# A change to a kernel

A Trainium2 kernel in raw Bass for eight cores. Each change is traced through the code before it is run; then its result is given, and at the end why.

## The inputs

From the reference program:

~~~python
kernel_name = 'mk_prb_d1_jaxref_2048_4272fd'
def setup_inputs(seed: int = 0):
    np.random.seed(seed)
    _w = jnp.asarray
    def _L0_attn_setup():
        import jax, jax.numpy as jnp
        import numpy as np
        HIDDEN = 2048
        HEADS = 16
        HEAD_DIM = HIDDEN // HEADS
        key = jax.random.key(seed)
        ks = jax.random.split(key, 9)
        B, S = (2, 2048)
        x = jax.random.normal(ks[0], (B, S, HIDDEN), dtype=jnp.float32)
        scale = 1.0 / np.sqrt(HIDDEN)
        Wq = jax.random.normal(ks[1], (HIDDEN, HIDDEN), dtype=jnp.float32) * scale
        Wk = jax.random.normal(ks[2], (HIDDEN, HIDDEN), dtype=jnp.float32) * scale
        Wv = jax.random.normal(ks[3], (HIDDEN, HIDDEN), dtype=jnp.float32) * scale
        Wo = jax.random.normal(ks[4], (HIDDEN, HIDDEN), dtype=jnp.float32) * scale
        bq = jnp.zeros((HIDDEN,), dtype=jnp.float32)
        bk = jnp.zeros((HIDDEN,), dtype=jnp.float32)
        bv = jnp.zeros((HIDDEN,), dtype=jnp.float32)
        bo = jnp.zeros((HIDDEN,), dtype=jnp.float32)
        return {'x': x, 'Wq': Wq, 'bq': bq, 'Wk': Wk, 'bk': bk, 'Wv': Wv, 'bv': bv, 'Wo': Wo, 'bo': bo}
    _L0_attn_in = _L0_attn_setup()
    def _L0_ffn_setup():
        import jax, jax.numpy as jnp
        import numpy as np
        TOP_K = 2
        EPS = 1e-06
        key = jax.random.key(seed)
        ks = jax.random.split(key, 5)
        B, S, D, E = (4, 2048, 2048, 8)
        sd = 1.0 / np.sqrt(D)
        return {'x': jax.random.normal(ks[0], (B, S, D), jnp.float32), 'router_w': jax.random.normal(ks[1], (D, E), jnp.float32) * sd, 'router_b': jnp.zeros((E,), jnp.float32), 'expert_w': jax.random.normal(ks[2], (E, D, D), jnp.float32) * sd, 'expert_b': jnp.zeros((E, D), jnp.float32), 'proj_w': jax.random.normal(ks[3], (D, D), jnp.float32) * sd, 'proj_b': jnp.zeros((D,), jnp.float32), 'norm_w': jnp.ones((D,), jnp.float32)}
    _L0_ffn_in = _L0_ffn_setup()
    _d = {
        "L0_attn_x": _L0_attn_in["x"],
        "L0_attn_Wq": _L0_attn_in["Wq"],
        "L0_attn_bq": _L0_attn_in["bq"],
        "L0_attn_Wk": _L0_attn_in["Wk"],
        "L0_attn_bk": _L0_attn_in["bk"],
        "L0_attn_Wv": _L0_attn_in["Wv"],
        "L0_attn_bv": _L0_attn_in["bv"],
        "L0_attn_Wo": _L0_attn_in["Wo"],
        "L0_attn_bo": _L0_attn_in["bo"],
        "L0_ffn_router_w": _L0_ffn_in["router_w"],
        "L0_ffn_router_b": _L0_ffn_in["router_b"],
        "L0_ffn_expert_w": _L0_ffn_in["expert_w"],
        "L0_ffn_expert_b": _L0_ffn_in["expert_b"],
        "L0_ffn_proj_w": _L0_ffn_in["proj_w"],
        "L0_ffn_proj_b": _L0_ffn_in["proj_b"],
        "L0_ffn_norm_w": _L0_ffn_in["norm_w"],
    }
    _x0 = _d["L0_attn_x"]
    _d["L0_attn_x"] = jax.random.normal(jax.random.fold_in(jax.random.key(seed), 1), (8, 2048, 2048), dtype=_x0.dtype)
    del _x0
    return _d
~~~

## The kernel

This version passes the check below. Parts that the changes do not touch are left out, as marked.

~~~python
import numpy as np
import ml_dtypes
from contextlib import ExitStack
import concourse.bass as bass
import concourse.mybir as mybir
from concourse.bass_utils import run_bass_kernel_spmd
F32 = mybir.dt.float32
BF16 = mybir.dt.bfloat16
I32 = mybir.dt.int32
AF = mybir.ActivationFunctionType
ALU = mybir.AluOpType
AX = mybir.AxisListType
PE = mybir.EngineType.PE
NEG = -1e30
S, D, NH, E, HD = 2048, 2048, 16, 8, 128
NT = S // 128
ND = D // 128
NC4 = D // 512
QSCALE = 1.0 / float(np.sqrt(HD))
EPS_LN, EPS_RMS = 1e-5, 1e-6
NS = (2 * S + E * 127) // 128
NV = NC4 * NT
NG = NV + 2 * NH * NC4
def qk_group(n):
    m = n - NV
    chunk, r = divmod(m, 16)
    return NC4 + chunk, r // 4, r % 4, chunk % 2
def by_vector(n):
    return n < NT or (n >= NV and n % 2 == 0)
def evicted(n):
    return sum(1 for m in range(n + 1) if by_vector(m) == by_vector(n))
EVICTED = [evicted(n) for n in range(NG)]
XG_AFTER = {NV + 1 + 3 * s: s for s in range(NS)}
NSTEP = NH * NT
PHASES = NC4
MOE_MM = ND + 1
WINDOWS = (60.0, 122.0, 122.0, 122.0, 30.0)
def step_weight(i):
    return 0.9 + 0.2 * (i + 1)
# ... lines 40 to 53 left out
def moe_schedule():
    out = [[[], [], []] for _ in range(NSTEP + 3)]
    for ph, (lo, hi) in enumerate(phase_steps()):
        total, places, done = NS * MOE_MM, 3 * (hi - lo), 0
        for n in range(places):
            upto = total * (n + 1) // places
            for u in range(done, upto):
                out[lo + n // 3][n % 3].append((ph * NS + u // MOE_MM, u % MOE_MM))
            done = upto
        assert done == total
    return out
MOE = moe_schedule()
NM = PHASES * NS
FIN = [[[m for m, j in part if j == MOE_MM - 1] for part in step] for step in MOE]
BEGUN, DONE = {}, {}
# ... lines 69 to 75 left out
def tgroups(g):
    return 1 if g % NT < 8 else 2
UBASE = [sum(tgroups(x) for x in range(g)) for g in range(NSTEP + 1)]
def longs(g):
    return sum(1 for x in range(g) if tgroups(x) == 2)
def build_program():
    nc = bass.Bass("TRN2", target_bir_lowering=False)
    def ext(name, shape, dt=F32):
        return nc.dram_tensor(name, shape, dt, kind="ExternalInput").ap()
    def internal(name, shape, dt):
        return nc.dram_tensor(name, shape, dt, kind="Internal").ap()
    dx = ext("x", [S, D])
# ... lines 88 to 100 left out
    dout = nc.dram_tensor("out", [S, D], F32, kind="ExternalOutput").ap()
    dxn = internal("xn_rows", [S, D], BF16)
    dtok = internal("tok", [NS * 128, 1], I32)
    dxg = internal("xg", [NS, 128, D], BF16)
    dqk = internal("qk", [2 * NH, 128, S], BF16)
    dv = internal("v", [S, D], BF16)
# ... lines 107 to 111 left out
    def sb(name, shape, dt, where=es, **kw):
        return where.enter_context(nc.sbuf_tensor(name, shape, dt, **kw))
    def ps(name, shape, dt, where):
        return where.enter_context(nc.psum_tensor(name, shape, dt))
# ... lines 116 to 126 left out
    sl2 = sb("sl2", [128, NT], I32)
    idx = sb("idx", [128, NS], I32)
    eoff = sb("eoff", [128, 40], I32)
    oht = sb("oht", [128, 40], BF16)
# ... lines 131 to 133 left out
    cor = sb("cor", [128, 2], F32)
    den2 = sb("den2", [128, 2], F32)
    rrec = sb("rrec", [128, 4], F32)
    ssq = sb("ssq", [128, 2], F32)
    lnv = sb("lnv", [128, 2], F32)
    rstd = sb("rstd", [128, 2], F32)
    bob = sb("bob", [128, D], BF16)
    es_x = ExitStack()
    xnT = sb("xnT", [128, ND * S], BF16, es_x, side="right")
    xt = [sb(f"xt{i}", [128, D], F32, es_x, side="right") for i in range(2)]
    xn = [sb(f"xn{i}", [128, D], BF16, es_x, side="right") for i in range(2)]
    bst = sb("bst", [128, 24], F32, es_x, side="right")
    mv = sb("mv", [128, 4], F32, es_x, side="right")
    rsig = sb("rsig", [128, 2], F32, es_x, side="right")
    bmu = sb("bmu", [128, 2], F32, es_x, side="right")
    s_rw = sb("s_rw", [128, ND * E], BF16, es_x, side="right")
    s_rb = sb("s_rb", [128, E], F32, es_x, side="right")
    tokc = sb("tokc_s", [128, NT], I32, es_x, side="right")
    zero = sb("zero", [128, 40], I32, es_x, side="right")
    def rt(name, n, dt=F32):
        return sb("r_" + name, [128, n], dt, es_x, side="right")
    lg, eq, cc, oh1, oh2, l2, pos = (rt(n, 128) for n in ("lg", "eq", "cc", "oh1", "oh2", "l2", "pos"))
    mx1, mx2, rr, dd, ex, den = (rt(n, NT) for n in ("mx1", "mx2", "rr", "dd", "ex", "den"))
# ... lines 157 to 160 left out
    es_s = ExitStack()
    wr = [sb(f"wr{i}", [128, ND * 512], BF16, es_s) for i in range(3)]
    gst = [sb(f"gst{i}", [128, 512], BF16, es_s) for i in range(4)]
    xgr = [sb(f"xgr{i}", [128, D], BF16, es_s) for i in range(2)]
    xgst = [sb(f"xgst{i}", [128, D], BF16, es_s) for i in range(2)]
    es_p = ExitStack()
    psT = [ps(f"psT{i}", [128, 1024], BF16, es_p) for i in range(2)]
    psR = ps("psR", [128, 512], F32, es_p)
    psG = [ps(f"psG{i}", [128, 512], F32, es_p) for i in range(5)]
    es_p.close()
    es_s.close()
    es_x.close()
    es_w = ExitStack()
    W = [sb(f"W{j}", [128, E * 512], BF16, es_w, side="right") for j in range(ND)]
    es_a = ExitStack()
    qt = [sb(f"qt{i}", [128, S], BF16, es_a) for i in range(2)]
    kt = [sb(f"kt{i}", [128, S], BF16, es_a) for i in range(2)]
    vt = [sb(f"vt{i}", [128, S], BF16, es_a) for i in range(2)]
    xgt = [sb(f"xgt{i}", [128, D], BF16, es_a) for i in range(3)]
    th = [sb(f"th{i}", [128, 512], F32, es_a) for i in range(2)]
    ys = [sb(f"ys{i}", [128, 512], BF16, es_a) for i in range(3)]
    ebs = [sb(f"ebs{i}", [128, 512], BF16, es_a) for i in range(2)]
    pr = [sb(f"pr{i}", [128, S], BF16, es_a) for i in range(2)]
    pt = [sb(f"pt{i}", [128, ND * 256], BF16, es_a) for i in range(2)]
    ot = [sb(f"ot{i}", [128, 256], BF16, es_a) for i in range(2)]
    es_q = ExitStack()
    psS = ps("psS", [128, 2048], F32, es_q)
    psP = ps("psP", [128, 1024], BF16, es_q)
    psO = ps("psO", [128, 512], F32, es_q)
    psM = [ps(f"psM{i}", [128, 512], F32, es_q) for i in range(2)]
    es_q.close()
    es_a.close()
    es_b = ExitStack()
    yb = [sb(f"yb{i}", [128, D], F32, es_b) for i in range(3)]
    es_e = ExitStack()
    y1 = [sb(f"y1{i}", [128, D], BF16, es_e) for i in range(2)]
    y2 = [sb(f"y2{i}", [128, D], BF16, es_e) for i in range(2)]
    tmp = sb("tmp", [128, D], F32, es_e)
    comb = sb("comb", [128, D], BF16, es_e)
    cT = [sb(f"cT{i}", [128, D], BF16, es_e) for i in range(2)]
    junk = sb("junk", [128, D], BF16, es_e)
    nwb = sb("nwb", [128, D], BF16, es_e)
    pbb = sb("pbb", [128, D], BF16, es_e)
    es_e.close()
    es_f = ExitStack()
    cat = [sb(f"cat{i}", [128, NH * 256], BF16, es_f) for i in range(2)]
    xf, zf = [], []
    for i in range(2):
        xf.append(sb(f"xf{i}", [128, D], F32, es_f))
        zf.append(sb(f"zf{i}", [128, D], F32, es_f))
    es_f.close()
    es_b.close()
    es_r = ExitStack()
    psC = [ps(f"psC{i}", [128, 1024], BF16, es_r) for i in range(2)]
    psE = [ps(f"psE{i}", [128, 512], F32, es_r) for i in range(6)]
    es_r.close()
    def sem(name):
        return es.enter_context(nc.semaphore(name))
    d_cb, d_c, d_rw, d_tz, d_idx = sem("d_cb"), sem("d_c"), sem("d_rw"), sem("d_tz"), sem("d_idx")
    d_w0 = [sem(f"d_w0{i}") for i in range(4)]
    d_x = [sem(f"d_x{i}") for i in range(2)]
    d_wr = [sem(f"d_wr{i}") for i in range(3)]
    d_xgr = [sem(f"d_xgr{i}") for i in range(2)]
    d_po, d_pw = sem("d_po"), sem("d_pw")
    d_W = [sem(f"d_W{j}") for j in range(ND)]
    d_q = [sem(f"d_q{i}") for i in range(2)]
    d_k = [sem(f"d_k{i}") for i in range(2)]
    d_v = [sem(f"d_v{i}") for i in range(2)]
    d_xgt = [sem(f"d_xgt{i}") for i in range(3)]
    d_eb = [sem(f"d_eb{i}") for i in range(2)]
    d_y1 = [sem(f"d_y1{i}") for i in range(2)]
    d_y2 = [sem(f"d_y2{i}") for i in range(2)]
    d_yb = [sem(f"d_yb{i}") for i in range(3)]
    d_nw, d_pb, d_bo = sem("d_nw"), sem("d_pb"), sem("d_bo")
    d_cat = [sem(f"d_cat{i}") for i in range(2)]
    d_xf = [sem(f"d_xf{i}") for i in range(2)]
    d_zf = [sem(f"d_zf{i}") for i in range(2)]
    s_xn = [sem(f"s_xn{i}") for i in range(2)]
    s_tok = sem("s_tok")
    s_g = [sem(f"s_g{i}") for i in range(4)]
    s_xg = [sem(f"s_xg{i}") for i in range(2)]
    s_y = [sem(f"s_y{i}") for i in range(3)]
    s_ot = [sem(f"s_ot{i}") for i in range(2)]
    s_z = [sem(f"s_z{i}") for i in range(3)]
    s_out = [sem(f"s_out{i}") for i in range(2)]
    p_xT, p_rt, p_g = sem("p_xT"), sem("p_rt"), sem("p_g")
    p_rank, p_xg = sem("p_rank"), sem("p_xg")
    p_s, p_t, p_pv, p_moe, p_w = sem("p_s"), sem("p_t"), sem("p_pv"), sem("p_moe"), sem("p_w")
    p_c, p_prj, p_o = sem("p_c"), sem("p_prj"), sem("p_o")
    v_ms, v_bn, v_bmu, v_xT, v_dd = sem("v_ms"), sem("v_bn"), sem("v_bmu"), sem("v_xT"), sem("v_dd")
    v_sel, v_slot, v_eo, v_g, v_xg = sem("v_sel"), sem("v_slot"), sem("v_eo"), sem("v_g"), sem("v_xg")
    v_max, v_sc, v_pt, v_y = sem("v_max"), sem("v_sc"), sem("v_pt"), sem("v_y")
    v_comb, v_c, v_prj, v_z, v_out = sem("v_comb"), sem("v_c"), sem("v_prj"), sem("v_z"), sem("v_out")
    a_rs, a_xn, a_xT, a_ex, a_g, a_xg = (sem("a_rs"), sem("a_xn"), sem("a_xT"), sem("a_ex"), sem("a_g"),
                                         sem("a_xg"))
    a_exp, a_cor, a_th, a_pt, a_o = sem("a_exp"), sem("a_cor"), sem("a_th"), sem("a_pt"), sem("a_o")
    a_tmp, a_c, a_ssq, a_rstd = sem("a_tmp"), sem("a_c"), sem("a_ssq"), sem("a_rstd")
    g_eb, g_y0, g_zx = sem("g_eb"), sem("g_y0"), sem("g_zx")
    def g_sem(n):
        return v_g if by_vector(n) else a_g
    def xnT8(jg, t):
        return xnT.ap().rearrange("p (j t) -> p j t", j=ND)[:, jg * 8:(jg + 1) * 8, t * 128:(t + 1) * 128]
    def three(ap, n):
        return ap.rearrange("p (a b) -> p a b", b=n)
    def pw_rows(j, c):
        return W[j // 2][:, (j % 2) * D + c * 512:(j % 2) * D + (c + 1) * 512]
    def wo_rows(j, c):
        return W[8 + j // 2][:, (j % 2) * D + c * 512:(j % 2) * D + (c + 1) * 512]
    def sync_program(q):
        q.dma_start(out=xt[0][:], in_=dx[0:128, :]).then_inc(d_x[0], 16)
        q.dma_start(out=cb[:], in_=dcb).then_inc(d_cb, 16)
        q.dma_start(out=xt[1][:], in_=dx[128:256, :]).then_inc(d_x[1], 16)
        q.dma_start(out=cf[:], in_=dcf).then_inc(d_c, 16)
        q.dma_start(out=cols[:], in_=dcols).then_inc(d_c, 16)
        q.dma_start(out=tokc[:], in_=dtokc).then_inc(d_c, 16)
        q.dma_start(out=s_rb[:], in_=drb.partition_broadcast(128)).then_inc(d_c, 16)
        q.wait_ge(v_ms, 3)
        q.dma_start(out=dtok.rearrange("(p s) o -> p (s o)", p=128), in_=zero[:, 0:NS]).then_inc(d_tz, 16)
        def group_store(n):
            q.wait_ge(g_sem(n), EVICTED[n])
            if n < NV:
                c, t = divmod(n, NT)
                to = dv[t * 128:(t + 1) * 128, c * 512:(c + 1) * 512]
            else:
                chunk, hl, nk, key = qk_group(n)
                h = (chunk - NC4) // 2 * 4 + hl
                to = dqk[key * NH + h, :, nk * 512:(nk + 1) * 512]
            q.dma_start(out=to, in_=gst[n % 4][:]).then_inc(s_g[n % 4], 16)
        for t in range(NT):
            q.wait_ge(a_xn, t + 1)
            if t + 2 < NT:
                q.dma_start(out=xt[t % 2][:], in_=dx[(t + 2) * 128:(t + 3) * 128, :]).then_inc(d_x[t % 2], 16)
            q.dma_start(out=dxn[t * 128:(t + 1) * 128, :], in_=xn[t % 2][:]).then_inc(s_xn[t % 2], 16)
            if t >= 2:
                group_store(t - 2)
        group_store(NT - 2)
        for n in range(NT - 1, NG):
            group_store(n)
            if n == NV - 20:
                q.wait_ge(s_tok, 16 * 2 * NT)
                q.dma_start(out=idx[:], in_=dtok.rearrange("(s p) o -> p (s o)", p=128),
                            allow_slow_non_contiguous=True).then_inc(d_idx, 16)
            if n - 1 in XG_AFTER:
                s = XG_AFTER[n - 1]
                q.wait_ge(v_xg, s + 1)
                q.wait_ge(a_xg, s + 1)
                q.dma_start(out=dxg[s], in_=xgst[s % 2][:]).then_inc(s_xg[s % 2], 16)
        for r in range(4):
            q.wait_ge(s_g[r], 16 * NG // 4)
        for r in range(2):
            q.wait_ge(s_xg[r], 16 * ((NS + 1 - r) // 2))
        def head_load(h):
            b = h % 2
            q.dma_start(out=qt[b][:], in_=dqk[h]).then_inc(d_q[b], 16)
            q.dma_start(out=kt[b][:], in_=dqk[NH + h]).then_inc(d_k[b], 16)
            q.dma_start(out=three(vt[b].ap(), 128),
                        in_=dv[:, h * 128:(h + 1) * 128].rearrange("(t p) d -> p t d", p=128)
                        ).then_inc(d_v[b], 16)
        def xg_load(m):
            q.dma_start(out=xgt[m % 3][:], in_=dxg[m % NS]).then_inc(d_xgt[m % 3], 16)
        def y_store(m):
            s, c = m % NS, m // NS
            q.wait_ge(v_y, m + 1)
            q.dma_start(out=dy[s * 128:(s + 1) * 128, c * 512:(c + 1) * 512], in_=ys[m % 3][:]
                        ).then_inc(s_y[m % 3], 16)
        head_load(0)
        head_load(1)
        for m in range(3):
            xg_load(m)
        for g in range(NSTEP):
            for part in FIN[g]:
                for m in part:
                    if m + 3 < NM:
                        q.wait_ge(p_moe, m + 1)
                        xg_load(m + 3)
                    if m:
                        y_store(m - 1)
            if g % NT == 4 and 1 <= g // NT < NH - 1:
                h = g // NT + 1
                q.wait_ge(p_s, UBASE[(h - 1) * NT])
                q.wait_ge(p_pv, (h - 1) * 8)
                head_load(h)
            if g == DONE[NM - 1][0]:
                y_store(NM - 1)
# ... lines 345 to 348 left out
        def cat_load(b):
            q.dma_start(out=three(cat[b % 2].ap(), 256),
                        in_=dcat[:, :, b * 256:(b + 1) * 256].rearrange("h d t -> d h t")
                        ).then_inc(d_cat[b % 2], 16)
        def x_load(t):
            q.dma_start(out=xf[t % 2][:], in_=dx[t * 128:(t + 1) * 128, :]).then_inc(d_xf[t % 2], 16)
        def z_load(t):
            q.dma_start(out=zf[t % 2][:], in_=dz[t * 128:(t + 1) * 128, :]).then_inc(d_zf[t % 2], 16)
        def z_store(t):
            q.wait_ge(v_z, t + 1)
            q.dma_start(out=dz[t * 128:(t + 1) * 128, :], in_=yb[t % 3][:]).then_inc(s_z[t % 3], 16)
        for t in range(NT - 2):
            z_store(t)
        q.wait_ge(v_comb, NT)
        q.wait_ge(s_ot[0], 16 * NH * 4)
        q.wait_ge(s_ot[1], 16 * NH * 4)
        cat_load(0)
        cat_load(1)
# ... lines 367 to 386 left out
                q.wait_ge(p_o, t * NC4)
                cat_load(t // 2 + 1)
        q.wait_ge(s_out[0], 16 * NT // 2)
        q.wait_ge(s_out[1], 16 * NT // 2)
    def pool_program(q):
        def weights(n):
            if n >= 3:
                q.wait_ge(p_g, 16 * (n - 2))
            of = dwv[n] if n < NC4 else dwqk[n - NC4]
            q.dma_start(out=wr[n % 3][:], in_=of, max_dma_last_dim=4096).then_inc(d_wr[n % 3], 16)
        def experts(k):
            q.dma_start(out=W[k % ND][:], in_=dew[k], max_dma_last_dim=2048).then_inc(d_W[k % ND], 16)
        def gather(s):
            if s >= 2:
                q.wait_ge(p_xg, 2 * (s - 1))
            q.indirect_dma_start(out=xgr[s % 2][:], out_offset=None, in_=dxn[:, :],
                                 in_offset=bass.IndirectOffsetOnAxis(ap=idx[:, s:s + 1], axis=0)
                                 ).then_inc(d_xgr[s % 2], 16)
        q.dma_start(out=s_rw[:], in_=drw).then_inc(d_rw, 16)
        q.wait_ge(d_x[0], 16)
        for r in range(4):
            q.dma_start(out=wr[0][:, r * 2048:(r + 1) * 2048], in_=dwv[0, :, r * 2048:(r + 1) * 2048]
                        ).then_inc(d_w0[r], 16)
        q.wait_ge(a_xn, 6)
        weights(1)
        q.wait_ge(a_xn, 12)
        weights(2)
        q.wait_ge(d_c, 16 * 4)
        q.wait_ge(d_tz, 16)
        q.wait_ge(v_slot, 1)
        for t in range(NT):
            for sl in (sl1, sl2):
                q.indirect_dma_start(out=dtok, out_offset=bass.IndirectOffsetOnAxis(ap=sl[:, t:t + 1], axis=0),
                                     in_=tokc[:, t:t + 1], in_offset=None).then_inc(s_tok, 16)
        weights(3)
        weights(4)
        weights(5)
        q.dma_start(out=bob[:], in_=dbo.partition_broadcast(128)).then_inc(d_bo, 16)
        q.wait_ge(s_xn[0], 16 * NT // 2)
        q.wait_ge(s_xn[1], 16 * NT // 2)
        q.wait_ge(d_idx, 16)
        q.wait_ge(s_tok, 16 * 2 * NT)
        q.wait_ge(v_eo, 1)
        for k in range(8):
            for s in range(5 * k, min(5 * k + 5, NS)):
                gather(s)
            if 6 + k < 12:
                weights(6 + k)
            experts(8 + k)
        q.wait_ge(p_g, NG)
        for j in range(8):
            experts(j)
        for r in range(4):
            q.wait_ge(s_g[r], 16 * NG // 4)
        for r in range(2):
            q.wait_ge(s_xg[r], 16 * ((NS + 1 - r) // 2))
        for b in range(2):
            q.memset(ebs[b][:], 0.0)
        q.drain()
        for c in range(NC4):
            if c >= 2:
                q.wait_ge(p_moe, (c - 1) * NS)
            q.dma_start(out=ebs[c % 2][0:E, :], in_=deb[:, c * 512:(c + 1) * 512]).then_inc(d_eb[c % 2], 16)
            if c:
                for j in range(ND):
                    q.wait_ge(p_w, (c - 1) * ND + j + 1)
                    experts(c * ND + j)
            q.wait_ge(p_moe, c * NS + 2)
            for k in range(2):
                q.dma_start(out=dpo[2 * c + k], in_=dpw[2 * c + k], max_dma_last_dim=2048).then_inc(d_po, 16)
        for r in range(3):
            q.wait_ge(s_y[r], 16 * ((NM + 2 - r) // 3))
        def rows(t):
            for y, d_y, sl in ((y1, d_y1, sl1), (y2, d_y2, sl2)):
                q.indirect_dma_start(out=y[t % 2][:], out_offset=None, in_=dy[:, :],
                                     in_offset=bass.IndirectOffsetOnAxis(ap=sl[:, t:t + 1], axis=0)
                                     ).then_inc(d_y[t % 2], 16)
        def residual(t):
            q.dma_start(out=yb[t % 3][:], in_=dxn[t * 128:(t + 1) * 128, :]).then_inc(d_yb[t % 3], 16)
        def with_bias(t):
            q.wait_ge(d_yb[t % 3], 16 * (t // 3 + 1))
            q.tensor_tensor(yb[t % 3][:], yb[t % 3][:], pbb[:], ALU.add).then_inc(g_y0, 1)
# ... lines 469 to 471 left out
        residual(0)
        q.wait_ge(s_ot[0], 16 * NH * 4)
        q.wait_ge(s_ot[1], 16 * NH * 4)
        q.dma_start(out=pbb[:], in_=dpb.partition_broadcast(128)).then_inc(d_pb, 16)
        q.dma_start(out=nwb[:], in_=dnw.partition_broadcast(128)).then_inc(d_nw, 16)
# ... lines 477 to 480 left out
        for t in range(NT):
# ... lines 482 to 489 left out
            if t < 8:
                q.wait_ge(p_w, PHASES * ND - 8 + t + 1)
                q.dma_start(out=W[8 + t][:], in_=dwo[t], max_dma_last_dim=2048).then_inc(d_W[8 + t], 16)
        q.wait_ge(d_bo, 16)
        for t in range(NT):
# ... lines 495 to 497 left out
            q.drain()
            q.tensor_tensor(zf[t % 2][:], zf[t % 2][:], xf[t % 2][:], ALU.add).then_inc(g_zx, 1)
    def pe_program(q):
        q.wait_ge(d_cb, 16)
        def transpose8(to, of, jg):
            for u in range(8):
                j = jg * 8 + u
                mm = q.transpose(to[:, u * 128:(u + 1) * 128], of[:, j * 128:(j + 1) * 128], ident)
            return mm
        def xn_transposes(t):
            q.wait_ge(a_xn, t + 1)
            for jg in range(2):
                if t:
                    q.wait_ge(v_xT if jg == 0 else a_xT, t)
                transpose8(psT[jg], xn[t % 2], jg).then_inc(p_xT, 1)
        def wait_chunk(c):
            q.wait_ge(d_wr[c % 3], 16 * (c // 3 + (c % 3 > 0)))
        def begin_group(n):
            if n >= 5:
                q.wait_ge(g_sem(n - 5), EVICTED[n - 5])
        def v_group(n):
            c, t = divmod(n, NT)
            begin_group(n)
            for j in range(ND):
                if n == 0 and j % 4 == 0:
                    q.wait_ge(d_w0[j // 4], 16)
                mm = q.matmul(psG[n % 5][:, :], xnT[:, j * S + t * 128:j * S + (t + 1) * 128],
                              wr[c % 3][:, j * 512:(j + 1) * 512], start=j == 0, stop=j == ND - 1)
            mm.then_inc(p_g, 1)
        xn_transposes(0)
        q.wait_ge(d_rw, 16)
# ... lines 529 to 546 left out
        for n in range(NV, NG):
# ... lines 548 to 551 left out
            for j in range(ND):
                mm = q.matmul(psG[n % 5][:, :], wr[chunk % 3][:, j * 512 + hl * 128:j * 512 + (hl + 1) * 128],
                              xnT[:, j * S + nk * 512:j * S + (nk + 1) * 512],
                              start=j == 0, stop=j == ND - 1)
            mm.then_inc(p_g, 1)
            if n in XG_AFTER:
                s = XG_AFTER[n]
                q.wait_ge(d_xgr[s % 2], 16 * (s // 2 + 1))
                for jg in range(2):
                    if s:
                        q.wait_ge(v_xg if jg == 0 else a_xg, s)
                    transpose8(psT[jg], xgr[s % 2], jg).then_inc(p_xg, 1)
        q.wait_ge(v_g, sum(1 for n in range(NG) if by_vector(n)))
        q.wait_ge(a_g, sum(1 for n in range(NG) if not by_vector(n)))
        q.wait_ge(v_xg, NS)
        q.wait_ge(a_xg, NS)
        q.wait_ge(v_eo, 1)
        place = {}
        def load_expert(m):
            place[m] = nc.values_load(eoff[0:1, m % NS:m % NS + 1], engines=[PE], min_val=0,
                                      max_val=(E - 1) * 512,
                                      skip_runtime_bounds_check_because="seven is the largest expert kept")
# ... lines 574 to 602 left out
        def scores(g, half):
# ... lines 604 to 608 left out
            if i == 0:
                q.wait_ge(d_q[h % 2], 16 * (h // 2 + 1))
                q.wait_ge(d_k[h % 2], 16 * (h // 2 + 1))
            row = qt[h % 2][:, i * 128:(i + 1) * 128]
            end = min(i + 1, 8 * half + 8)
# ... lines 614 to 623 left out
        def probs(g, k):
            i = g % NT
            if k == 0:
                q.wait_ge(v_sc, g + 1)
                if g:
                    q.wait_ge(a_pt, g)
            else:
                q.wait_ge(v_pt, longs(g + 1))
            for u in range(min(8, i + 1 - 8 * k)):
                mm = q.transpose(psP[:, u * 128:(u + 1) * 128],
                                 pr[g % 2][:, (8 * k + u) * 128:(8 * k + u + 1) * 128], ident)
            mm.then_inc(p_t, 1)
        def values(k):
# ... lines 637 to 643 left out
            if a == 0:
                q.wait_ge(d_v[h % 2], 16 * (h // 2 + 1))
            last = 2 * a + 1
            for j in range(last):
                q.matmul(psO[:, 0:256], vt[h % 2][:, j * 128:(j + 1) * 128], pt[k % 2][:, j * 256:(j + 1) * 256],
                         start=j == 0, stop=False)
            q.matmul(psO[:, 128:256], vt[h % 2][:, last * 128:(last + 1) * 128],
                     pt[k % 2][:, last * 256 + 128:(last + 1) * 256], start=False, stop=True).then_inc(p_pv, 1)
        for g in range(NSTEP + 2):
            if g < NSTEP:
# ... lines 654 to 667 left out
        def comb_transposes(t):
            q.wait_ge(v_comb, t + 1)
            for jg in range(2):
                if t:
                    q.wait_ge(v_c if jg == 0 else a_c, t)
                transpose8(psC[jg], comb, jg).then_inc(p_c, 1)
        comb_transposes(0)
        q.wait_ge(d_pw, 16 * 8)
# ... lines 676 to 704 left out
    def vector_program(q):
        q.memset(epsc[:], EPS_LN).then_inc(v_ms, 1)
        q.memset(epsr[:], EPS_RMS).then_inc(v_ms, 1)
        q.memset(zero[:], 0).then_inc(v_ms, 1)
        def xT_out(t):
            q.wait_ge(p_xT, 2 * t + 1)
            q.tensor_copy(xnT8(0, t), three(psT[0].ap(), 128)).then_inc(v_xT, 1)
        def v_first(n):
            q.wait_ge(p_g, n + 1)
            if n >= 4:
                q.wait_ge(s_g[n % 4], 16 * (n // 4))
            q.tensor_copy(gst[n % 4][:], psG[n % 5][:, :]).then_inc(v_g, 1)
        for t in range(NT):
            b = t % 2
            q.wait_ge(d_x[b], 16 * (t // 2 + 1))
            for c in range(4):
                q.bn_stats(bst[:, c * 6:(c + 1) * 6], xt[b][:, c * 512:(c + 1) * 512])
            q.drain()
            q.bn_aggr(mv[:, 2 * b:2 * b + 2], bst[:]).then_inc(v_bn, 1)
            if t:
                xT_out(t - 1)
            q.wait_ge(a_rs, t + 1)
            q.drain()
            q.tensor_scalar(bmu[:, b:b + 1], mv[:, 2 * b:2 * b + 1], rsig[:, b:b + 1], -1.0, ALU.mult, ALU.mult
                            ).then_inc(v_bmu, 1)
            if t >= 2:
                v_first(t - 2)
        xT_out(NT - 1)
        v_first(NT - 2)
        q.wait_ge(d_c, 16 * 4)
        q.tensor_scalar_mul(bqs[:], cols[:, 0:NH], QSCALE)
        v_first(NT - 1)
        def wide(ap):
            return ap.unsqueeze(2).to_broadcast([128, NT, E])
        def across(ap):
            return ap.unsqueeze(1).to_broadcast([128, NT, E])
        def pick(of, mx, oh):
            q.tensor_reduce(mx[:], three(of[:], E), AX.X, ALU.max)
            q.drain()
            q.tensor_tensor(three(eq[:], E), three(of[:], E), wide(mx[:]), ALU.is_equal)
            q.drain()
            q.tensor_tensor(three(cc[:], E), three(eq[:], E), across(c_w8), ALU.mult)
            q.drain()
            q.tensor_reduce(rr[:], three(cc[:], E), AX.X, ALU.max)
            q.drain()
            q.tensor_tensor(three(oh[:], E), three(cc[:], E), wide(rr[:]), ALU.is_equal)
            q.drain()
# ... lines 752 to 810 left out
        for n in range(NV, NG):
            if by_vector(n):
                chunk, hl, nk, key = qk_group(n)
                h = (chunk - NC4) // 2 * 4 + hl
                q.wait_ge(p_g, n + 1)
                q.wait_ge(s_g[n % 4], 16 * (n // 4))
                if key:
                    q.tensor_scalar(gst[n % 4][:], psG[n % 5][:, :], cols[:, NH + h:NH + h + 1], None, ALU.add
# ... lines 819 to 822 left out
            if n in XG_AFTER:
                s = XG_AFTER[n]
                q.wait_ge(p_xg, 2 * s + 1)
                if s >= 2:
                    q.wait_ge(s_xg[s % 2], 16 * (s // 2))
                q.tensor_copy(xgst[s % 2][:, 0:1024], psT[0][:]).then_inc(v_xg, 1)
        def row_max(g, half):
            i, b = g % NT, g % 2
# ... lines 831 to 836 left out
            else:
                q.tensor_reduce(nsec[:, b:b + 1], psS[:, o:o + n], AX.X, ALU.max, negate=True)
                q.drain()
                q.tensor_tensor(nmax[:, 2 * b + 1:2 * b + 2], nmax[:, 2 * b:2 * b + 1], nsec[:, b:b + 1], ALU.min
                                ).then_inc(v_max, 1)
        def scale(g):
            i, b = g % NT, g % 2
            q.wait_ge(a_exp, UBASE[g + 1])
# ... lines 845 to 859 left out
            q.drain()
            q.tensor_scalar_mul(pr[b][:, 0:1024], pr[b][:, 0:1024], rrec[:, 2 * b:2 * b + 1]).then_inc(v_sc, 1)
        def products(tiles):
            for m in tiles:
                q.wait_ge(a_th, m + 1)
                if m >= 3:
                    q.wait_ge(s_y[m % 3], 16 * (m // 3))
                q.scalar_tensor_tensor(ys[m % 3][:], th[m % 2][:], 1.0, psM[m % 2][:, :], ALU.add, ALU.mult
                                       ).then_inc(v_y, 1)
        def probs_out(g):
            k, r = divmod(g, 2)
            q.wait_ge(p_t, UBASE[g] + 1)
            if k >= 2 and r == 0:
                q.wait_ge(p_pv, k - 1)
            q.tensor_copy(three(pt[k % 2].ap(), 256)[:, 0:8, r * 128:(r + 1) * 128], three(psP.ap(), 128)
                          ).then_inc(v_pt, 1)
# ... lines 876 to 888 left out
        def combine(t):
            q.wait_ge(a_tmp, t + 1)
            q.wait_ge(d_y2[t % 2], 16 * (t // 2 + 1))
            if t:
                q.wait_ge(p_c, 2 * t)
            q.scalar_tensor_tensor(comb[:], y2[t % 2][:], wt2[:, t:t + 1], tmp[:], ALU.mult, ALU.add
                                   ).then_inc(v_comb, 1)
        def cT_out(t):
            q.wait_ge(p_c, 2 * t + 1)
            if t >= 2:
                q.wait_ge(p_prj, (t - 1) * NC4)
            q.tensor_copy(cT[t % 2][:, 0:1024], psC[0][:]).then_inc(v_c, 1)
        def projected(t, c):
            n = t * NC4 + c
            q.wait_ge(p_prj, n + 1)
            q.tensor_tensor(yb[t % 3][:, c * 512:(c + 1) * 512], yb[t % 3][:, c * 512:(c + 1) * 512],
                            psE[n % 6][:, :], ALU.add).then_inc(v_prj, 1)
        def normed(t):
            q.wait_ge(a_rstd, t + 1)
            q.drain()
            q.scalar_tensor_tensor(yb[t % 3][:], yb[t % 3][:], rstd[:, t % 2:t % 2 + 1], nwb[:], ALU.mult, ALU.mult
                                   ).then_inc(v_z, 1)
# ... lines 911 to 926 left out
        for t in range(NT):
            q.wait_ge(g_zx, t + 1)
            for c in range(NC4):
                n = NT * NC4 + t * NC4 + c
                q.wait_ge(p_o, t * NC4 + c + 1)
                q.tensor_tensor(zf[t % 2][:, c * 512:(c + 1) * 512], zf[t % 2][:, c * 512:(c + 1) * 512],
                                psE[n % 6][:, :], ALU.add).then_inc(v_out, 1)
    def scalar_program(q):
        def xT_out(t):
            q.wait_ge(p_xT, 2 * t + 2)
            q.copy(xnT8(1, t), three(psT[1].ap(), 128)).then_inc(a_xT, 1)
        def v_out(n):
            q.wait_ge(p_g, n + 1)
            if n >= 4:
                q.wait_ge(s_g[n % 4], 16 * (n // 4))
            q.copy(gst[n % 4][:], psG[n % 5][:, :]).then_inc(a_g, 1)
        q.wait_ge(v_ms, 2)
        for t in range(NT):
            b = t % 2
            q.wait_ge(v_bn, t + 1)
            q.activation(lnv[:, b:b + 1], mv[:, 2 * b + 1:2 * b + 2], AF.Ln, bias=epsc[:])
            q.drain()
            q.activation(rsig[:, b:b + 1], lnv[:, b:b + 1], AF.Exp, scale=-0.5).then_inc(a_rs, 1)
            if t:
                xT_out(t - 1)
            q.wait_ge(v_bmu, t + 1)
            if t >= 2:
                q.wait_ge(p_xT, 2 * (t - 1))
                q.wait_ge(s_xn[b], 16 * (t // 2))
            q.activation(xn[b][:], xt[b][:], AF.Identity, bias=bmu[:, b:b + 1], scale=rsig[:, b:b + 1]
                         ).then_inc(a_xn, 1)
        xT_out(NT - 1)
        q.wait_ge(v_dd, 1)
        q.activation(ex[:], dd[:], AF.Exp).then_inc(a_ex, 1)
        for n in range(NT, NG):
            if n < NV:
                v_out(n)
            elif not by_vector(n):
                chunk, hl, nk, key = qk_group(n)
                h = (chunk - NC4) // 2 * 4 + hl
                q.wait_ge(p_g, n + 1)
                q.wait_ge(s_g[n % 4], 16 * (n // 4))
                bias = cols[:, NH + h:NH + h + 1] if key else bqs[:, h:h + 1]
                q.activation(gst[n % 4][:], psG[n % 5][:, :], AF.Identity, bias=bias,
                             scale=1.0 if key else QSCALE).then_inc(a_g, 1)
            if n in XG_AFTER:
                s = XG_AFTER[n]
                q.wait_ge(p_xg, 2 * s + 2)
                if s >= 2:
                    q.wait_ge(s_xg[s % 2], 16 * (s // 2))
                q.copy(xgst[s % 2][:, 1024:2048], psT[1][:]).then_inc(a_xg, 1)
        def tanhs(tiles):
            for m in tiles:
                q.wait_ge(p_moe, m + 1)
                if m >= 2:
                    q.wait_ge(v_y, m - 1)
                q.activation(th[m % 2][:], psM[m % 2][:, :], AF.Tanh, scale=0.5).then_inc(a_th, 1)
        def exps(g, half):
            i, b = g % NT, g % 2
# ... lines 986 to 988 left out
            if half:
                q.activation(cor[:, b:b + 1], nmax[:, 2 * b:2 * b + 1], AF.Exp, scale=-1.0,
                             bias=nmax[:, 2 * b + 1:2 * b + 2]).then_inc(a_cor, 1)
            elif g >= 2:
                q.wait_ge(p_t, UBASE[g - 1])
            q.activation(pr[b][:, lo:hi], psS[:, o:o + hi - lo], AF.Exp,
                         bias=nmax[:, 2 * b + half:2 * b + half + 1],
                         accum_out=rsum[:, 2 * b + half:2 * b + half + 1]).then_inc(a_exp, 1)
        def probs_out(g):
            k, r = divmod(g, 2)
            lo, hi = 8 * (tgroups(g) - 1), g % NT + 1
            q.wait_ge(p_t, UBASE[g + 1])
            if k >= 2 and r == 0:
                q.wait_ge(p_pv, k - 1)
            q.copy(three(pt[k % 2].ap(), 256)[:, lo:hi, r * 128:(r + 1) * 128],
                   three(psP[:, 0:(hi - lo) * 128], 128)).then_inc(a_pt, 1)
        for g in range(NSTEP + 3):
            if g:
                tanhs(FIN[g - 1][2])
            if g < NSTEP:
# ... lines 1009 to 1028 left out
        def scaled(t):
            q.wait_ge(d_y1[t % 2], 16 * (t // 2 + 1))
            if t:
                q.wait_ge(v_comb, t)
            q.activation(tmp[:], y1[t % 2][:], AF.Copy, scale=wt1[:, t:t + 1]).then_inc(a_tmp, 1)
        def cT_out(t):
            q.wait_ge(p_c, 2 * t + 2)
            if t >= 2:
                q.wait_ge(p_prj, (t - 1) * NC4)
            q.copy(cT[t % 2][:, 1024:2048], psC[1][:]).then_inc(a_c, 1)
# ... lines 1039 to 1041 left out
        for t in range(NT + 1):
            if t:
# ... lines 1044 to 1049 left out
                q.drain()
                q.activation(rstd[:, b:b + 1], lnv[:, b:b + 1], AF.Exp, scale=-0.5).then_inc(a_rstd, 1)
            if t + 2 < NT:
                scaled(t + 2)
# ... lines 1054 to 1078 left out
def _chunks(w):
    return np.ascontiguousarray(w.reshape(ND, 128, NC4, 512).transpose(2, 1, 0, 3)).reshape(NC4, 128, ND * 512)
# ... lines 1081 to 1084 left out
    def rows(w):
        return np.ascontiguousarray(w.reshape(8, 2, 128, D).transpose(0, 2, 1, 3)).reshape(8, 128, 2 * D)
# ... lines 1087 to 1100 left out
def kernel(L0_attn_x, L0_attn_Wq, L0_attn_bq, L0_attn_Wk, L0_attn_bk,
# ... lines 1102 to 1105 left out
    W = dict(
# ... lines 1107 to 1131 left out
~~~

## The check

Each version is built for the chip and then run in the instruction-level simulator with its race detector on. The run must end, and the outputs must be finite and agree with the reference within bounds. A version can fail by a data race, a semaphore race, a deadlock, NaN or inf, wrong values, a read of memory that it has not written, or a refusal by the build. The simulator fills memory that was never written with NaN and refuses most reads of bytes that still belong to an earlier tile.

## Change 1, to the kernel above

~~~diff
--- before.py
+++ after.py
@@ -140,9 +140,9 @@
     bob = sb("bob", [128, D], BF16)
     es_x = ExitStack()
     xnT = sb("xnT", [128, ND * S], BF16, es_x, side="right")
-    xt = [sb(f"xt{i}", [128, D], F32, es_x, side="right") for i in range(2)]
-    xn = [sb(f"xn{i}", [128, D], BF16, es_x, side="right") for i in range(2)]
-    bst = sb("bst", [128, 24], F32, es_x, side="right")
+    xt = [sb(f"xt{i}", [128, D], F32, es_x, side="right") for i in range(4)]
+    xn = [sb(f"xn{i}", [128, D], BF16, es_x, side="right") for i in range(3)]
+    bst = sb("bst", [128, 48], F32, es_x, side="right")
     mv = sb("mv", [128, 4], F32, es_x, side="right")
     rsig = sb("rsig", [128, 2], F32, es_x, side="right")
     bmu = sb("bmu", [128, 2], F32, es_x, side="right")
@@ -173,9 +173,10 @@
     es_w = ExitStack()
     W = [sb(f"W{j}", [128, E * 512], BF16, es_w, side="right") for j in range(ND)]
     es_a = ExitStack()
-    qt = [sb(f"qt{i}", [128, S], BF16, es_a) for i in range(2)]
-    kt = [sb(f"kt{i}", [128, S], BF16, es_a) for i in range(2)]
-    vt = [sb(f"vt{i}", [128, S], BF16, es_a) for i in range(2)]
+    qt, kt, vt = [], [], []
+    for i in range(2):
+        for held, name in ((qt, "qt"), (kt, "kt"), (vt, "vt")):
+            held.append(sb(f"{name}{i}", [128, S], BF16, es_a))
     xgt = [sb(f"xgt{i}", [128, D], BF16, es_a) for i in range(3)]
     th = [sb(f"th{i}", [128, 512], F32, es_a) for i in range(2)]
     ys = [sb(f"ys{i}", [128, 512], BF16, es_a) for i in range(3)]
@@ -218,7 +219,7 @@
         return es.enter_context(nc.semaphore(name))
     d_cb, d_c, d_rw, d_tz, d_idx = sem("d_cb"), sem("d_c"), sem("d_rw"), sem("d_tz"), sem("d_idx")
     d_w0 = [sem(f"d_w0{i}") for i in range(4)]
-    d_x = [sem(f"d_x{i}") for i in range(2)]
+    d_x = [sem(f"d_x{i}") for i in range(4)]
     d_wr = [sem(f"d_wr{i}") for i in range(3)]
     d_xgr = [sem(f"d_xgr{i}") for i in range(2)]
     d_po, d_pw = sem("d_po"), sem("d_pw")
@@ -235,7 +236,7 @@
     d_cat = [sem(f"d_cat{i}") for i in range(2)]
     d_xf = [sem(f"d_xf{i}") for i in range(2)]
     d_zf = [sem(f"d_zf{i}") for i in range(2)]
-    s_xn = [sem(f"s_xn{i}") for i in range(2)]
+    s_xn = [sem(f"s_xn{i}") for i in range(3)]
     s_tok = sem("s_tok")
     s_g = [sem(f"s_g{i}") for i in range(4)]
     s_xg = [sem(f"s_xg{i}") for i in range(2)]
@@ -274,6 +275,8 @@
         q.dma_start(out=cols[:], in_=dcols).then_inc(d_c, 16)
         q.dma_start(out=tokc[:], in_=dtokc).then_inc(d_c, 16)
         q.dma_start(out=s_rb[:], in_=drb.partition_broadcast(128)).then_inc(d_c, 16)
+        for t in range(2, 4):
+            q.dma_start(out=xt[t][:], in_=dx[t * 128:(t + 1) * 128, :]).then_inc(d_x[t], 16)
         q.wait_ge(v_ms, 3)
         q.dma_start(out=dtok.rearrange("(p s) o -> p (s o)", p=128), in_=zero[:, 0:NS]).then_inc(d_tz, 16)
         def group_store(n):
@@ -286,20 +289,33 @@
                 h = (chunk - NC4) // 2 * 4 + hl
                 to = dqk[key * NH + h, :, nk * 512:(nk + 1) * 512]
             q.dma_start(out=to, in_=gst[n % 4][:]).then_inc(s_g[n % 4], 16)
+        def head_load(h):
+            b = h % 2
+            q.dma_start(out=qt[b][:], in_=dqk[h]).then_inc(d_q[b], 16)
+            q.dma_start(out=kt[b][:], in_=dqk[NH + h]).then_inc(d_k[b], 16)
+            q.dma_start(out=three(vt[b].ap(), 128),
+                        in_=dv[:, h * 128:(h + 1) * 128].rearrange("(t p) d -> p t d", p=128)
+                        ).then_inc(d_v[b], 16)
         for t in range(NT):
             q.wait_ge(a_xn, t + 1)
-            if t + 2 < NT:
-                q.dma_start(out=xt[t % 2][:], in_=dx[(t + 2) * 128:(t + 3) * 128, :]).then_inc(d_x[t % 2], 16)
-            q.dma_start(out=dxn[t * 128:(t + 1) * 128, :], in_=xn[t % 2][:]).then_inc(s_xn[t % 2], 16)
+            if t + 4 < NT:
+                q.dma_start(out=xt[t % 4][:], in_=dx[(t + 4) * 128:(t + 5) * 128, :]).then_inc(d_x[t % 4], 16)
+            q.dma_start(out=dxn[t * 128:(t + 1) * 128, :], in_=xn[t % 3][:]).then_inc(s_xn[t % 3], 16)
             if t >= 2:
                 group_store(t - 2)
         group_store(NT - 2)
         for n in range(NT - 1, NG):
             group_store(n)
-            if n == NV - 20:
+            if n == NV - 12:
                 q.wait_ge(s_tok, 16 * 2 * NT)
                 q.dma_start(out=idx[:], in_=dtok.rearrange("(s p) o -> p (s o)", p=128),
                             allow_slow_non_contiguous=True).then_inc(d_idx, 16)
+            if n == NG - 27 or n == NG - 11:
+                h = int(n == NG - 11)
+                for r in range(4):
+                    q.wait_ge(s_g[r], 16 * (NV + 2 * NC4 * NC4) // 4)
+                q.wait_ge(p_g, NG - 32 + 16 * h)
+                head_load(h)
             if n - 1 in XG_AFTER:
                 s = XG_AFTER[n - 1]
                 q.wait_ge(v_xg, s + 1)
@@ -309,13 +325,6 @@
             q.wait_ge(s_g[r], 16 * NG // 4)
         for r in range(2):
             q.wait_ge(s_xg[r], 16 * ((NS + 1 - r) // 2))
-        def head_load(h):
-            b = h % 2
-            q.dma_start(out=qt[b][:], in_=dqk[h]).then_inc(d_q[b], 16)
-            q.dma_start(out=kt[b][:], in_=dqk[NH + h]).then_inc(d_k[b], 16)
-            q.dma_start(out=three(vt[b].ap(), 128),
-                        in_=dv[:, h * 128:(h + 1) * 128].rearrange("(t p) d -> p t d", p=128)
-                        ).then_inc(d_v[b], 16)
         def xg_load(m):
             q.dma_start(out=xgt[m % 3][:], in_=dxg[m % NS]).then_inc(d_xgt[m % 3], 16)
         def y_store(m):
@@ -323,8 +332,6 @@
             q.wait_ge(v_y, m + 1)
             q.dma_start(out=dy[s * 128:(s + 1) * 128, c * 512:(c + 1) * 512], in_=ys[m % 3][:]
                         ).then_inc(s_y[m % 3], 16)
-        head_load(0)
-        head_load(1)
         for m in range(3):
             xg_load(m)
         for g in range(NSTEP):
@@ -393,7 +400,7 @@
             if n >= 3:
                 q.wait_ge(p_g, 16 * (n - 2))
             of = dwv[n] if n < NC4 else dwqk[n - NC4]
-            q.dma_start(out=wr[n % 3][:], in_=of, max_dma_last_dim=4096).then_inc(d_wr[n % 3], 16)
+            q.dma_start(out=wr[n % 3][:], in_=of, max_dma_last_dim=2048).then_inc(d_wr[n % 3], 16)
         def experts(k):
             q.dma_start(out=W[k % ND][:], in_=dew[k], max_dma_last_dim=2048).then_inc(d_W[k % ND], 16)
         def gather(s):
@@ -407,10 +414,12 @@
         for r in range(4):
             q.dma_start(out=wr[0][:, r * 2048:(r + 1) * 2048], in_=dwv[0, :, r * 2048:(r + 1) * 2048]
                         ).then_inc(d_w0[r], 16)
-        q.wait_ge(a_xn, 6)
+        q.wait_ge(a_xn, 9)
         weights(1)
-        q.wait_ge(a_xn, 12)
+        q.wait_ge(a_xn, 14)
         weights(2)
+        weights(3)
+        weights(4)
         q.wait_ge(d_c, 16 * 4)
         q.wait_ge(d_tz, 16)
         q.wait_ge(v_slot, 1)
@@ -418,12 +427,10 @@
             for sl in (sl1, sl2):
                 q.indirect_dma_start(out=dtok, out_offset=bass.IndirectOffsetOnAxis(ap=sl[:, t:t + 1], axis=0),
                                      in_=tokc[:, t:t + 1], in_offset=None).then_inc(s_tok, 16)
-        weights(3)
-        weights(4)
         weights(5)
         q.dma_start(out=bob[:], in_=dbo.partition_broadcast(128)).then_inc(d_bo, 16)
-        q.wait_ge(s_xn[0], 16 * NT // 2)
-        q.wait_ge(s_xn[1], 16 * NT // 2)
+        for r in range(3):
+            q.wait_ge(s_xn[r], 16 * ((NT + 2 - r) // 3))
         q.wait_ge(d_idx, 16)
         q.wait_ge(s_tok, 16 * 2 * NT)
         q.wait_ge(v_eo, 1)
@@ -509,7 +516,7 @@
             for jg in range(2):
                 if t:
                     q.wait_ge(v_xT if jg == 0 else a_xT, t)
-                transpose8(psT[jg], xn[t % 2], jg).then_inc(p_xT, 1)
+                transpose8(psT[jg], xn[t % 3], jg).then_inc(p_xT, 1)
         def wait_chunk(c):
             q.wait_ge(d_wr[c % 3], 16 * (c // 3 + (c % 3 > 0)))
         def begin_group(n):
@@ -714,19 +721,23 @@
             if n >= 4:
                 q.wait_ge(s_g[n % 4], 16 * (n // 4))
             q.tensor_copy(gst[n % 4][:], psG[n % 5][:, :]).then_inc(v_g, 1)
+        def stats(t):
+            q.wait_ge(d_x[t % 4], 16 * (t // 4 + 1))
+            for c in range(4):
+                q.bn_stats(bst[:, t % 2 * 24 + c * 6:t % 2 * 24 + (c + 1) * 6], xt[t % 4][:, c * 512:(c + 1) * 512])
+            q.drain()
+            q.bn_aggr(mv[:, 2 * (t % 2):2 * (t % 2) + 2], bst[:, t % 2 * 24:t % 2 * 24 + 24]).then_inc(v_bn, 1)
+        stats(0)
         for t in range(NT):
             b = t % 2
-            q.wait_ge(d_x[b], 16 * (t // 2 + 1))
-            for c in range(4):
-                q.bn_stats(bst[:, c * 6:(c + 1) * 6], xt[b][:, c * 512:(c + 1) * 512])
-            q.drain()
-            q.bn_aggr(mv[:, 2 * b:2 * b + 2], bst[:]).then_inc(v_bn, 1)
+            if t + 1 < NT:
+                stats(t + 1)
+            q.wait_ge(a_rs, t + 1)
+            q.drain()
+            q.tensor_scalar(bmu[:, b:b + 1], mv[:, 2 * b:2 * b + 1], rsig[:, b:b + 1], -1.0, ALU.mult, ALU.mult
+                            ).then_inc(v_bmu, 1)
             if t:
                 xT_out(t - 1)
-            q.wait_ge(a_rs, t + 1)
-            q.drain()
-            q.tensor_scalar(bmu[:, b:b + 1], mv[:, 2 * b:2 * b + 1], rsig[:, b:b + 1], -1.0, ALU.mult, ALU.mult
-                            ).then_inc(v_bmu, 1)
             if t >= 2:
                 v_first(t - 2)
         xT_out(NT - 1)
@@ -940,21 +951,26 @@
             if n >= 4:
                 q.wait_ge(s_g[n % 4], 16 * (n // 4))
             q.copy(gst[n % 4][:], psG[n % 5][:, :]).then_inc(a_g, 1)
-        q.wait_ge(v_ms, 2)
-        for t in range(NT):
+        def deviation(t):
             b = t % 2
             q.wait_ge(v_bn, t + 1)
             q.activation(lnv[:, b:b + 1], mv[:, 2 * b + 1:2 * b + 2], AF.Ln, bias=epsc[:])
             q.drain()
             q.activation(rsig[:, b:b + 1], lnv[:, b:b + 1], AF.Exp, scale=-0.5).then_inc(a_rs, 1)
+        q.wait_ge(v_ms, 2)
+        deviation(0)
+        for t in range(NT):
+            b = t % 2
+            if t + 1 < NT:
+                deviation(t + 1)
+            q.wait_ge(v_bmu, t + 1)
+            if t >= 3:
+                q.wait_ge(p_xT, 2 * (t - 2))
+                q.wait_ge(s_xn[t % 3], 16 * (t // 3))
+            q.activation(xn[t % 3][:], xt[t % 4][:], AF.Identity, bias=bmu[:, b:b + 1], scale=rsig[:, b:b + 1]
+                         ).then_inc(a_xn, 1)
             if t:
                 xT_out(t - 1)
-            q.wait_ge(v_bmu, t + 1)
-            if t >= 2:
-                q.wait_ge(p_xT, 2 * (t - 1))
-                q.wait_ge(s_xn[b], 16 * (t // 2))
-            q.activation(xn[b][:], xt[b][:], AF.Identity, bias=bmu[:, b:b + 1], scale=rsig[:, b:b + 1]
-                         ).then_inc(a_xn, 1)
         xT_out(NT - 1)
         q.wait_ge(v_dd, 1)
         q.activation(ex[:], dd[:], AF.Exp).then_inc(a_ex, 1)
~~~

### Trace

1. Hunks in order.
 - `xt` goes 2→4, `xn` 2→3, `bst` 24→48 columns, all on the right side.
 - `qt`, `kt`, `vt` are allocated interleaved on the left.
 - `d_x` becomes 4 semaphores and `s_xn` 3.
 - Sync loads tiles 2 and 3 up front and reloads at `t + 4`. The `idx` load moves to `n == NV - 12`, and heads 0 and 1 load at n = NG-27 and NG-11.
 - Pool splits `wr` loads at 2048, waits `a_xn` 9 and 14, issues `weights(3)` and `weights(4)` before the scatters, and waits three `s_xn`.
 - PE transposes from `xn[t % 3]`.
 - Vector runs `stats(t + 1)` ahead. Scalar runs `deviation(t + 1)` ahead and moves `xT_out(t - 1)` after the Identity.

2. Space. Right side: `xnT` 65536, `xt` 32768, `xn` 12288, printed small tensors about 4.7 KB, so about 115.3 KB. Left `es_s`: 49152+4096+8192+8192 = 69632. Together that is about 185,000 bytes beside the persistent tensors. The later phase already holds `W` 131072 + `es_a` 71680 = 202752 beside the same persistent tensors. Lines 157-160 are left out; they would need over 17 KB to matter.

3. Overlay of `W` on the grown right side. `W[0..7]` cover `xnT`, `W[8..11]` exactly cover `xt`, `W[12]` covers `xn[0..1]`, and `W[13]` covers `xn[2]` and the start of the small tensors; the rest reach `W[14]`. Can `experts(8)` land while these are read? Pool first waits all `s_xn`, `s_tok`, `d_tz` and `v_eo`. The routing behind `v_eo` depends on every transposed tile. The printed small tensors used to sit under `W[11]` (k = 3) and are now overwritten at k = 5 or 6, which is later.

4. `s_xn` totals: tiles 0,3,…,15 give 6, and residues 1 and 2 give 5 each. `(NT + 2 - r) // 3` gives 6, 5, 5, which agrees.

5. `xt` reuse. Tile 4 goes into `xt[0]` after `a_xn` ≥ 1, so Identity(0) is finished. It followed `v_bmu` 1, which followed stats(0), so both readers are done. Tile 15 is loaded at t = 11 into slot 3, and `d_x[3]` reaches 64 = 16*(15//4+1). One DMA per semaphore is in flight.

6. `xn` reuse. Identity(3) waits `p_xT` ≥ 2, both halves of tile 0, and `s_xn[0]` ≥ 16. Identity(15) waits `p_xT` ≥ 26, tiles 0..12, and `s_xn[0]` ≥ 80, five stores. Slot 0's previous owner is tile 12, so both readers are covered.

7. Two-slot statistics with lookahead. stats(t+1) overwrites `mv` of t-1. Vector waited `a_rs` ≥ t on trip t-1, so deviation(t-1) has read it, and the drain inside `stats` follows vector's own `bmu` read. `bst` now alternates halves, and a drain separates each reuse.
 - bmu(t) overwrites the value Identity(t-2) reads. `a_rs` ≥ t+1 comes from deviation(t), issued after Identity(t-2) with a drain before its Exp.
 - deviation(t) overwrites `rsig` of t-2. Vector's read is covered by `v_bmu` ≥ t-1, waited before Identity(t-2), and scalar's read by that drain.
 - Does Identity see its own `rsig`? A drain of deviation(t+1) lies between. On the last trip, `v_bmu` 16 follows `a_rs` 16.
 - `lnv` reuse is separated by the drain of the intervening deviation.

8. Can the reordering deadlock? Scalar trip t needs `v_bn` t+2, so vector must have ended trip t-1: xT_out(t-2) and v_first(t-3). Transposes(t-2) need `a_xn` t-1 and `a_xT` t-2, both from scalar trips up to t-2. Group t-3 needs at most scalar trip t-1, even if PE puts transposes(t-1) ahead of it.
 - Vector now emits bmu(t) before xT_out(t-1), so nothing waiting for bmu is delayed by it. Scalar's Identity(t) no longer waits behind transposes(t-1).
 - Data for stats(t+1) is issued on sync trip t-3, after group_store(t-6) at most on the preceding trip; that eviction belongs to vector trip t-4.
 - PE lines 529-546 are left out. The former v_first(t-2) sat before bmu(t+1), so a PE order needing transposes(t+1) before group t-2 would already have hung.

9. Pool order. `weights(3)` and `weights(4)` need `p_g` 16 and 32. Groups 16..31 are evicted by scalar after `v_dd`, which asks nothing of pool's scatters. Sync blocks on `s_tok` only at n = 52, after issuing its store. Pool then needs `p_g` 32, `d_c`, `d_tz` and `v_slot`, none of which needs sync past n = 52, so it reaches the scatters. `weights(5)` needs 48, available since sync has stored through 52. Group 65 then asks for the first gather, with `d_idx` issued at 52. No cycle closes.

10. Chunk counts on `d_wr` keep their order per slot: chunk 3 on slot 0, chunk 4 on slot 1. `wait_chunk(4)` still needs 32. The 2048 limit divides the 8192-element row.

11. Early head loads, the riskiest place. `wr0` spans left offsets 0..16383 and `wr1` 16384..32767. `qt0`, `kt0`, `vt0` take 0..12287; `qt1`, `kt1`, `vt1` take 12288..24575, crossing into `wr1`. The last use of `wr0` is chunk 9, groups 144..159; the wait for head 0 is `p_g` ≥ 160. Chunk 10 on `wr1` is groups 160..175; head 1 waits `p_g` ≥ 176. The Trainium skill's TensorE page says matmuls complete in program order, so the count on a group's last matmul covers its reads.

12. Is the DRAM data for heads 0 and 1 landed? V is groups 0..63; chunks 4 and 5 (heads 0-3) are 64..95. The waits ask 16*96//4 = 384 on each `s_g`, exactly 24 stores per residue. The DMA page warns about transfers sharing a semaphore. Here eviction n waits `s_g[n % 4]` ≥ 16*(n//4), so store n cannot start before n-4 has landed. The 384 is exact. At n = 165 and 181 the waits are already reachable, so no hang.

13. The interleaved allocation changes what `yb` later covers. `yb[0]`, offsets 0..8191, covered `qt0` and `qt1`; now it covers `qt0` and `kt0`. `residual(0)` precedes the `s_ot` waits, and lines 469-471 are left out. Whatever freed `qt1` for head 15 had to follow the last score matmul. Each such matmul takes its query and key operands together, so `kt0` is free too. `vt0` and `qt1` lie under `yb[1]`; the printed code shows only `residual(0)` before the `s_ot` waits.

14. PSUM tiles and eviction rules are untouched. `three` and the semaphores exist before `head_load` is called.

15. No fault follows. The riskiest access is head 1's load over `wr1`, closed by `q.wait_ge(p_g, NG - 32 + 16 * h)` and the 384 waits. Residual doubt lies in the left-out lines around `residual(0)` and the PE loop. The forecast is a pass.

Verdict before the run: it passes the check (chance of passing: 88 in 100).

### Result

The version failed with a data race.

~~~text
RaceCondition: Single-core race (core 0)
WRITE(pr1) without proper synchronization with prior op READ(gst1) that updates s_g1 to 768, but this WRITE only waited on s_g1 >= 752. The prior op is SDMA packets on HWDGE queue of SP (qSPDynamicHW) engines 0,1,2,3,4,5,6,7,8,9,10,11,12,13,14,15 (#273 on engine 0).
Prior Instruction I-30647 :  SP DMACopy out=[dt.bfloat16@qk_set+8126976:[[2048, 128], [1, 512]]] in=[dt.bfloat16@gst1_set:[[512, 128], [1, 512]]] queue=qSPDynamicHW mode=Copy oob_is_err=True cce_op=AluOpType.bypass single_packet=False ant_dge_precooked=True  update:S[s_g1]+=16
Current Instruction I-26982 : ACT Activation out=[dt.bfloat16@pr1_set:[[2048, 128], [1, 256]], dt.float32@rsum_set+2:[[4, 128], [1, 1]]] in=[dt.float32@psS_set+1024:[[2048, 128], [1, 256]], dt.float32@nmax_set+2:[[4, 128], [1, 1]], 1, 0] func=ActivationFunctionType.Exp  update:S[a_exp]++1
~~~

## Trying a fix

The pending read is SP's store from `gst1`, the 48th on `s_g[1]`, group 189, ending at 768. The current write is ACT's exp into `pr1`; its 752 comes from the eviction of group 189, 16*(189//4). On the left side `pr[1]` starts at byte 50176, exactly where `gst[1]` starts. Formerly `head_load(0)` followed SP's full `s_g` and `s_xg` waits, so PE's `d_q` and `d_k` waits carried them to every exp. Moving `head_load` into the group loop leaves only 384. `pr` also covers the other `gst` tiles, whose last stores lost the same order, and `pt` covers `xgst`. One repair puts both full sets of waits before attention. PE is the place: its score matmuls precede all these writes, on ACT and Vector, and the early loads stay.

~~~diff
--- before.py
+++ after.py
@@ -573,4 +573,8 @@
         q.wait_ge(v_xg, NS)
         q.wait_ge(a_xg, NS)
+        for r in range(4):
+            q.wait_ge(s_g[r], 16 * NG // 4)
+        for r in range(2):
+            q.wait_ge(s_xg[r], 16 * ((NS + 1 - r) // 2))
         q.wait_ge(v_eo, 1)
         place = {}
~~~

PE now waits for 768 on each `s_g` and for 320 and 304 on `s_xg` before its first score matmul, so exps and the later `pr` and `pt` writes follow every staging store. These stores need only evictions and transposes already issued, so no cycle closes. No space or total changes. The remaining risk is a later fault hidden until now, chiefly `residual(0)` over `kt0` beside left-out lines; that weighs little. Chance of passing: 89 in 100.

The patched version passed the check.

The run confirms that full store waits on PE cure the race and that no later fault shows; the patched version was not run on a chip. The early head loads stay. PE now holds even the first scores, although `exps(0, 0)` writes only 128 columns of `pr0`, over `wr[2]`, so their overlap with the last stores is given up. Waits on ACT before its first `exps` look like another place; no run tested it.

## Why change 1 failed

The Trainium skill's DMA page says that only the full increment means a transfer is done. Evictions prove the store four groups earlier, not the last on each slot, so PE's `v_g` and `a_g` waits do not free the staging tiles. Before the change the position of `head_load(0)` protected them, over the same overlay. On a chip, Exp could corrupt key data still being stored; harm was not run.

The trace in hindsight. Step 11 called the early loads "the riskiest place" but checked only `qt`, `kt` and `vt` against `wr`. It treated the moved load as dangerous only for the bytes it writes. No step asked what the moved `d_q` count had been proving to others.

Step 1 noted where the heads now load, and step 12 established the 384, which by itself leaves the last 24 stores of each slot uncovered; the eviction waits cover all of these but the last. Step 2 had the 71680 total but never placed its members, so neither `pr` over `gst` nor `pt` over `xgst` came up.

Step 15's "No fault follows" is false, and the forecast rests on it. The `p_g` wait that it quotes does clear `wr1` for head 1's load, and the 384 waits do show that the rows it reads have landed. Neither orders the other writers of the phase after the last stores. The patched version gives those writers the full counts through PE.

To carry over. When a load is moved ahead of a block of waits, list every buffer of the new phase that overlays the old one, and check that each writer, not only the moved load, is still ordered after the last use of the old bytes, through that load's semaphore or by another wait.
